# A change to a kernel

A Trainium2 kernel in raw Bass. Each change is traced through the code before it is run; then its result is given, and at the end why.

## The inputs

From the reference program:

~~~python
kernel_name = 'mk_flamingo_gated_d2_seqx_r4_34f6e3'
~~~

The reference program's inputs, by name, type and shape:

~~~text
x: float32 [4, 512, 512]
ctx_2048: float32 [4, 512, 512]
mask_BxSxS2_ff0: float32 [4, 512, 512]
g_xattn: float32 [2]
g_ffn: float32 [2]
L0_xattn_wq: float32 [512, 512]
L0_xattn_bq: float32 [512]
L0_xattn_wk: float32 [512, 512]
L0_xattn_bk: float32 [512]
L0_xattn_wv: float32 [512, 512]
L0_xattn_bv: float32 [512]
L0_xattn_wo: float32 [512, 512]
L0_xattn_bo: float32 [512]
L0_ffn_gate_up_packed: int32 [2816, 64]
L0_ffn_gate_up_scales: float16 [4, 2816]
L0_ffn_down_packed: int32 [512, 176]
L0_ffn_down_scales: float16 [11, 512]
L1_xattn_wq: float32 [512, 2048]
L1_xattn_wk: float32 [512, 512]
L1_xattn_wv: float32 [512, 512]
L1_xattn_wo: float32 [2048, 512]
L1_xattn_wk_ctx: float32 [512, 512]
L1_xattn_wv_ctx: float32 [512, 512]
L1_xattn_q_norm_w: float32 [128]
L1_xattn_k_norm_w: float32 [128]
L1_ffn_router_w: float32 [64, 512]
L1_ffn_w_gate: float32 [64, 512, 192]
L1_ffn_w_up: float32 [64, 512, 192]
L1_ffn_w_down: float32 [64, 192, 512]
~~~

## The kernel

This version passes the check below. Parts that the changes do not touch are left out, as marked.

~~~python
from contextlib import ExitStack
import numpy as np
import concourse.bass as bass
from concourse import mybir
ALU = mybir.AluOpType
ACT = mybir.ActivationFunctionType
AX = mybir.AxisListType
F32 = mybir.dt.float32
F32R = mybir.dt.float32r
BF16 = mybir.dt.bfloat16
F16 = mybir.dt.float16
I32 = mybir.dt.int32
U32 = mybir.dt.uint32
P = 128
B = 4
S = 512
D = 512
KC = D // P
NT = S // P
T = B * S
TILES = T // P
# ... lines 22 to 25 left out
        self.eng, self.sem, self.n = eng, sem, 0
    def restart(self):
        self.eng.sem_clear(self.sem)
        self.n = 0
# ... lines 30 to 33 left out
def wait_apart(eng, begun, sem, value):
    eng.wait_ge(begun, 1)
    eng.wait_ge(sem, value)
# ... lines 37 to 39 left out
def clear_all(eng, sems):
    numbers = sorted(sem.num for sem in sems)
    while numbers:
        first = numbers[0]
        run = [n for i, n in enumerate(numbers) if n == first + i]
        eng.sem_clear(range(first, first + len(run)))
        numbers = numbers[len(run):]
class Stage:
# ... lines 48 to 50 left out
        self.nc, self.ctx, self.name, self.sems = nc, ctx, name, []
    def sb(self, name, shape, dt):
        return self.ctx.enter_context(self.nc.sbuf_tensor(f"{self.name}_{name}", shape, dt))
    def ps(self, name, shape, dt):
        return self.ctx.enter_context(self.nc.psum_tensor(f"{self.name}_{name}", shape, dt))
    def sem(self, name):
        made = self.nc.semaphore(f"{self.name}_{name}")
        if any(word in name for word in self.OF_DMAS):
            self.kept.append(made)
            return made.__enter__()
        self.sems.append(self.ctx.enter_context(made))
        return self.sems[-1]
    def clear(self):
        def share(eng, k):
            quarter = -(-len(self.sems) // 4)
            clear_all(eng, self.sems[k * quarter:(k + 1) * quarter])
        with self.nc.Block() as block:
            @block.sync
            def _(sp):
                share(sp, 0)
            @block.scalar
            def _(act):
                share(act, 1)
            @block.vector
            def _(dve):
                share(dve, 2)
            @block.gpsimd
            def _(pool):
                share(pool, 3)
def rows(ap):
    return ap.rearrange("(t p) n -> p t n", p=P)
def row_of(ap, n, width):
    return bass.AP(tensor=ap.tensor, offset=ap.offset + n, ap=[[0, P], [1, width]])
def mm3(pe, out, lhsT, rhs, first, last, **kw):
    (lh, ll), (rh, rl) = lhsT, rhs
    pe.matmul(out, ll, rh, start=first, stop=False, **kw)
    pe.matmul(out, lh, rl, start=False, stop=False, **kw)
    return pe.matmul(out, lh, rh, start=False, stop=last, **kw)
# ... lines 89 to 104 left out
    step(dve.tensor_scalar(m["scaled"][:], x, m["sinv"][:], 127.0, ALU.mult, ALU.min))
    step(dve.tensor_scalar(m["scaled"][:], m["scaled"][:], -127.0, ROUND, ALU.max, ALU.add))
    return dve.tensor_scalar(out, m["scaled"][:], ROUND, None, ALU.subtract)
def constants(st, nc):
    c = {"ident": st.sb("ident", [P, P], F32), "identb": st.sb("identb", [P, P], BF16),
         "ones": st.sb("ones", [P, P], F32), "mhalf": st.sb("mhalf", [P, 1], F32)}
    return c
def make_constants(pool, c, made):
    pool.memset(c["ident"][:], 0.0).then_inc(made, 1)
    pool.memset(c["ones"][:], 1.0).then_inc(made, 1)
    pool.memset(c["mhalf"][:], -0.5).then_inc(made, 1)
    pool.wait_ge(made, 3)
    pool.affine_select(out=c["ident"][:], in_=c["ident"][:], compare_op=ALU.not_equal, fill=1.0, base=0,
                       pattern=[[-1, P]], channel_multiplier=1).then_inc(made, 1)
    pool.wait_ge(made, 4)
    pool.tensor_copy(c["identb"][:], c["ident"][:]).then_inc(made, 1)
CONSTS = 5
def layer0_attention(nc, d, x_out):
    with ExitStack() as ctx:
        st = Stage(nc, ctx, "a0")
        sb, ps, sem = st.sb, st.ps, st.sem
        c = constants(st, nc)
        gate = sb("gate", [P, 1], F32)
# ... lines 128 to 148 left out
        m["scaled"] = sb("scaled", [P, D], F32)
# ... lines 150 to 160 left out
        prob = sb("prob", [P, 4, S], F32)
        probT = sb("probT", [P, 2, 4 * P], F32)
        nmax = sb("nmax", [P, 4], F32)
        rsum = sb("rsum", [P, H0], F32)
        rinv = sb("rinv", [P, H0], F32)
        o = sb("o", [P, D], F32)
        qo = sb("qo", [P, D], BF16)
        oT = sb("oT", [P, KC, P], BF16)
        score, probT_ps, o_ps = bank[0:4], bank[4:6], bank[6]
# ... lines 170 to 177 left out
        batch_stored, begun = sem("batch_stored"), sem("begun")
        q_stacked = (q_stacked, sem("q_stacked_odd"))
        mask_loaded = (mask_loaded, sem("mask_loaded_odd"))
        x_src = d["x"].rearrange("b (t p) n -> b p t n", p=P)
        mask_src = d["mask"].rearrange("b (t p) n -> (b t) p n", p=P)
        ctxT_src = d["ctxT"].rearrange("b (k p) s -> b p k s", p=P)
        x_dst = x_out.rearrange("(g p) n -> g p n", p=P)
# ... lines 185 to 293 left out
                            def turn(h):
                                pe.wait_ge(expd, h + 1)
                                if h >= 2:
                                    pe.wait_ge((copied_dve, copied_act)[h % 2], h // 2)
                                for l in range(NT):
                                    mm = pe.transpose(probT_ps[h % 2][:, l * P:l * P + P],
                                                      prob[:, h % 4, l * P:l * P + P], c["ident"][:])
                                mm.then_inc(turned, 1)
                            def weigh(h):
                                pe.wait_ge((copied_dve, copied_act)[h % 2], h // 2 + 1)
                                for l in range(NT):
                                    mm = pe.matmul(o_ps[:, h * D0:h * D0 + D0], probT[:, h % 2, l * P:l * P + P],
                                                   v[:, l, h * D0:h * D0 + D0], start=(l == 0), stop=(l == NT - 1))
                                mm.then_inc(summed, 1)
# ... lines 308 to 344 left out
                        dve.tensor_scalar(diag[:], c["ident"][:], m["s"][:], None, ALU.mult).then_inc(x_quant, 1)
# ... lines 346 to 399 left out
        st = Stage(nc, ctx, "w0")
        sb, sem = st.sb, st.sem
        nat = [sb(f"nat{i}", [P, KC, D], F32) for i in range(2)]
        full = [sb(f"full{i}", [P, KC, D], F32) for i in range(2)]
# ... lines 404 to 406 left out
        amax, scale, inv = (sb(n, [P, 2, KC], F32) for n in ("amax", "scale", "inv"))
        diag = sb("diag", [P, KC, P], F32)
        loaded, made, rounded, turned, copied, spread, spread_out, split_hi, split_lo, step_dve, gated = (
            sem(n) for n in "loaded made rounded turned copied spread spread_out split_hi split_lo step_dve gated".split())
# ... lines 411 to 413 left out
            def _(sp):
                for to, of in ((nat[0], "L0_wq"), (nat[1], "L0_wo"), (full[0], "L0_wkT"), (full[1], "L0_wvT")):
                    sp.dma_start(to[:], d[of].rearrange("(k p) n -> p k n", p=P)).then_inc(loaded, 16)
                sp.dma_start(bq[:], d["L0_bq"].rearrange("(p k) -> p k", p=P)).then_inc(loaded, 16)
                sp.dma_start(bk[:], d["L0_bk"].rearrange("(p k) -> p k", p=P)).then_inc(loaded, 16)
                sp.dma_start(bv_row[:], row_of(d["L0_bv"], 0, D)).then_inc(loaded, 16)
                sp.dma_start(bo_row[:], row_of(d["L0_bo"], 0, D)).then_inc(loaded, 16)
                sp.dma_start(gate[:], row_of(d["g_xattn"], 0, 1)).then_inc(loaded, 16)
            @block.gpsimd
            def _(pool):
                make_constants(pool, c, made)
            @block.scalar
            def _(act):
                act.wait_ge(loaded, 16 * LOADS)
                act.activation(gate[:], gate[:], ACT.Tanh).then_inc(gated, 1)
                act.activation(wk[0][:], full[0][:], ACT.Copy).then_inc(split_hi, 1)
                act.activation(wv[0][:], full[1][:], ACT.Copy).then_inc(split_hi, 1)
# ... lines 431 to 461 left out
                    ds = dve.tensor_scalar(diag[:, j], c["ident"][:], scale[:, 1, j:j + 1], None, ALU.mult)
# ... lines 463 to 478 left out
SUB = 2
# ... lines 480 to 482 left out
        st = Stage(nc, ctx, "f4")
        sb, sem = st.sb, st.sem
# ... lines 485 to 491 left out
        scale = [sb(f"scale{i}", [P, I0], F16) for i in range(2)]
        code, sign = sb("code", [P, I0], I32), sb("sign", [P, I0], I32)
        over4, over6, size, half = (sb(n, [P, I0], BF16) for n in ("over4", "over6", "size", "half"))
        full = [sb(f"full{i}", [P, I0], F32) for i in range(2)]
        shift = sb("shift", [P, 1], I32)
        loaded = [sem("loaded0"), sem("loaded1")]
        shift_loaded, used, dequantised, split_hi, split_lo, step_dve = (
            sem(n) for n in "shift_loaded used dequantised split_hi split_lo step_dve".split())
# ... lines 500 to 514 left out
            def _(act):
                for n, (*_, w, to) in enumerate(work):
                    act.wait_ge(dequantised, n + 1)
                    act.activation(to[0], full[n % 2][:, 0:w], ACT.Copy).then_inc(split_hi, 1)
# ... lines 519 to 550 left out
        st = Stage(nc, ctx, "f0")
        sb, ps, sem = st.sb, st.ps, st.sem
# ... lines 553 to 556 left out
        gate = sb("gate", [P, 1], F32)
# ... lines 558 to 570 left out
        gu_ps, xT_ps, y_ps = bank[0:4], bank[4:6], bank[6:8]
# ... lines 572 to 575 left out
        loaded = [sem("loaded0"), sem("loaded1")]
        stored = [sem("stored0"), sem("stored1")]
        of_round = (normed, x_turned, x_hi, x_lo, gu_done, tanhed, h_made, h_hi, h_lo, y_done, squared,
                    var_ready, rstd_ready, ms_ready, rms_ready, y_used)
        x_src = x_in.rearrange("(n t p) d -> n p t d", p=P, t=SUB)
        x_dst = x_out.rearrange("(n t p) d -> n p t d", p=P, t=SUB)
# ... lines 582 to 646 left out
                    def turn(u):
                        for t in range(SUB):
                            pe.wait_ge(normed, u * SUB + t + 1)
                            for k in range(KC):
                                mm = pe.transpose(xT_ps[t][:, k * P:k * P + P], xn[:, t, k * P:k * P + P], c["ident"][:])
                            mm.then_inc(x_turned, 1)
# ... lines 653 to 740 left out
H1 = 16
G1 = 4
HD = 128
CTX = S
M1 = CTX + S
QK_EPS = 1e-6
SCALE1 = float(1.0 / np.sqrt(HD))
Q_CHUNKS = H1 * HD // 512
K_SELF, V_SELF, K_CTX, V_CTX = Q_CHUNKS, Q_CHUNKS + 1, Q_CHUNKS + 2, Q_CHUNKS + 3
CHUNKS = Q_CHUNKS + 4
TURNED = Q_CHUNKS + 2
def layer1_projections(nc, d, x_in, scr):
    with ExitStack() as ctx:
        st = Stage(nc, ctx, "p1")
        sb, ps, sem = st.sb, st.ps, st.sem
# ... lines 756 to 773 left out
        turned = [sb(f"turned{i}", [P, TURNED, 512], F32R) for i in range(2)]
        vs = [sb(f"vs{i}", [P, 2, 512], F32R) for i in range(2)]
        bank = [ps(f"bank{i}", [P, 512], F32) for i in range(8)]
        pr_ps, t_ps, x_ps = bank[0:4], bank[4:6], bank[6]
# ... lines 778 to 781 left out
        of_round = [s[n] for n in ("normed x_turned x_hi x_lo c_hi c_lo produced squared summed_sq ms_ready rms_ready "
                                   "rotated added scaled turned_ps t_hi t_lo v_hi v_lo var_ready rstd_ready chunk_free").split()]
        x_src = x_in.rearrange("(g p) d -> g p d", p=P)
# ... lines 785 to 787 left out
        with nc.Block() as block:
            @block.sync
            def _(sp):
                with sp.Fori(0, B) as b:
                    with sp.Fori(0, NT) as t:
                        g = b * NT + t
                        pass_wait(sp, s["passed_sp"], s["in_used"], g + 1)
                        sp.dma_start(x[:], x_src[g]).then_inc(s["x_loaded"], 16)
                        sp.dma_start(cx[:], ctxT_src[b, t]).then_inc(s["c_loaded"], 16)
# ... lines 797 to 812 left out
                                pool.tensor_tensor(roped[:, n % 2], cosed[:, n % 2], rot[:, n % 2], ALU.add).then_inc(s["added"], 1)
# ... lines 814 to 858 left out
            def _(pe):
                pe.wait_ge(s["consts_made"], CONSTS)
                with pe.Fori(0, B) as b:
                    with pe.Fori(0, NT) as t:
# ... lines 863 to 866 left out
                        def turn(n):
# ... lines 868 to 900 left out
            def _(dve):
                step = Chain(dve, s["step_dve"])
                dve.sem_inc(s["round_done"], 1)
                dve.sem_inc(s["in_used"], 1)
                with dve.Fori(0, B) as b:
                    with dve.Fori(0, NT) as t:
# ... lines 907 to 922 left out
                        for n, ch in enumerate(order):
                            dve.wait_ge(s["produced"], n + 1)
                            src = pr_ps[n % 4][:]
# ... lines 926 to 956 left out
                                    dve.tensor_tensor(rop, rop, r, ALU.mult).then_inc(s["scaled"], 1)
                            else:
# ... lines 959 to 961 left out
                                dve.sem_inc(s["chunk_free"], 1)
                                dve.wait_ge(s["rms_ready"], n_t + 1)
                                dve.tensor_tensor(rop, rop, r, ALU.mult).then_inc(s["scaled"], 1)
# ... lines 965 to 969 left out
                        dve.wait_ge(s["t_lo"], TURNED)
                        step(dve.tensor_copy(r_out[:], rr[:, 0:Q_CHUNKS]))
                        clear_all(dve, of_round)
                        dve.sem_inc(s["out_ready"], 1)
                        dve.sem_inc(s["round_done"], 1)
        st.clear()
def split_layer1_weights(nc, d, w, cosw, sinw, kw):
    with ExitStack() as ctx:
        st = Stage(nc, ctx, "w1")
        sb, sem = st.sb, st.sem
        full = [sb(f"full{i}", [P, KC, 512], F32) for i in range(2)]
        nw = sb("nw", [P, 2, HD], F32)
        nwr = sb("nwr", [P, 2, HD], F32)
        cos, sin = sb("cos", [P, NT, HD], F32), sb("sin", [P, NT, HD], F32)
        loaded = [sem("loaded0"), sem("loaded1")]
        tables_loaded, split_hi, split_lo = (sem(n) for n in "tables_loaded split_hi split_lo".split())
        src = [(d["L1_wq"], q * 512) for q in range(Q_CHUNKS)] + [
            (d[n], 0) for n in ("L1_wk", "L1_wv", "L1_wk_ctx", "L1_wv_ctx")]
        with nc.Block() as block:
            @block.sync
            def _(sp):
                for to, of in ((cos, "cos"), (sin, "sin")):
                    sp.dma_start(to[:], d[of].rearrange("(t p) n -> p t n", p=P)).then_inc(tables_loaded, 16)
                for i, n in enumerate(("L1_q_norm", "L1_k_norm")):
                    sp.dma_start(nw[:, i], row_of(d[n], 0, HD)).then_inc(tables_loaded, 16)
                    half = HD // 2
                    sp.dma_start(nwr[:, i, 0:half], row_of(d[n], half, half)).then_inc(tables_loaded, 16)
                    sp.dma_start(nwr[:, i, half:], row_of(d[n], 0, half)).then_inc(tables_loaded, 16)
                for n, (a, col) in enumerate(src):
                    if n >= 2:
                        sp.wait_ge(split_lo, n - 1)
                    sp.dma_start(full[n % 2][:], a.rearrange("(k p) n -> p k n", p=P)[:, :, col:col + 512]).then_inc(loaded[n % 2], 16)
            @block.scalar
            def _(act):
                for n in range(CHUNKS):
                    act.wait_ge(loaded[n % 2], 16 * (n // 2 + 1))
                    act.activation(w[0][:, n], full[n % 2][:], ACT.Copy).then_inc(split_hi, 1)
            @block.vector
            def _(dve):
                dve.wait_ge(tables_loaded, 8 * 16)
                dve.tensor_copy(kw[:], nw[:, 1])
                for i in range(2):
                    for table, by, to in ((cos, nw, cosw), (sin, nwr, sinw)):
                        dve.tensor_tensor(to[:, i], table[:], by[:, i:i + 1].to_broadcast([P, NT, HD]), ALU.mult)
                for n in range(CHUNKS):
                    dve.wait_ge(split_hi, n + 1)
                    dve.tensor_tensor(w[1][:, n], full[n % 2][:], w[0][:, n].bitcast(F32), ALU.subtract).then_inc(split_lo, 1)
        st.clear()
def layer1_scratch(nc):
    def pair(name, shape):
        return [nc.dram_tensor(f"{name}_{p}", shape, F32, kind="Internal").ap() for p in ("hi", "lo")]
    return {"q": pair("l1_q", (B, NT, P, Q_CHUNKS, 512)), "k": pair("l1_k", (B, P, G1, M1)),
# ... lines 1022 to 1027 stand in the diff
        sb, ps, sem = st.sb, st.ps, st.sem
        c = constants(st, nc)
# ... lines 1030 to 1291 stand in the diff
CAP = P
ROW = D + E
OUT_ROWS = T + CAP
def route(nc, d, x_in, table, out, slots):
    with ExitStack() as ctx:
        st = Stage(nc, ctx, "r1")
        sb, ps, sem = st.sb, st.ps, st.sem
        c = constants(st, nc)
        gate = sb("gate", [P, 1], F32)
        wr = sb("wr", [P, KC, E], F32)
        mhalf4 = sb("mhalf4", [P, NT], F32)
        rank = sb("rank", [P, NT], F32)
        slot_no = sb("slot_no", [E, CAP], F32)
        zeros = sb("zeros", [P, ROW], F32)
        x = [sb(f"x{i}", [P, NT, D], F32) for i in range(2)]
        tab = [sb(f"tab{i}", [P, NT, ROW], F32) for i in range(2)]
        stats, mv = sb("stats", [P, NT, 6], F32), sb("mv", [P, NT, 2], F32)
        ve, rstd = sb("ve", [P, NT], F32), sb("rstd", [P, NT], F32)
        xT = sb("xT", [P, KC, NT * P], F32)
        nmax, total, inv, gs = (sb(n, [P, NT], F32) for n in ("nmax", "total", "inv", "gs"))
        ex, score, left, key = (sb(n, [P, NT, E], F32) for n in ("ex", "score", "left", "key"))
# ... lines 1313 to 1316 left out
        x_ps = [ps(f"x_ps{i}", [P, D], F32) for i in range(NT)]
        logit_ps = ps("logit_ps", [P, NT, E], F32)
        key_ps = ps("key_ps", [E, NT * P], F32)
        slot_ps = ps("slot_ps", [P, E], F32)
        names = ("consts_made consts_loaded gated zero_stored round_done var_ready rstd_ready normed x_turned x_copied "
                 "logits_done maxed expd tab_ready keyed key_turned key_copied firsts_ready slots_turned slots_ready step_dve "
                 "passed_dve passed_sp")
        s = {n: sem(n) for n in names.split()}
        loaded = [sem("loaded0"), sem("loaded1")]
        stored = [sem("stored0"), sem("stored1")]
        of_round = [s[n] for n in ("var_ready rstd_ready normed x_turned x_copied logits_done maxed expd tab_ready "
                                   "keyed key_turned key_copied").split()]
        x_src = x_in[0:T].rearrange("(b t p) d -> b p t d", p=P, t=NT)
        t_dst = table[0:T].rearrange("(b t p) d -> b p t d", p=P, t=NT)
        with nc.Block() as block:
            @block.sync
            def _(sp):
                for to, of in ((wr[:], d["router_wT"].rearrange("(k p) e -> p k e", p=P)), (rank[:], d["rank"]),
                               (slot_no[:], bass.AP(tensor=d["slot_no"].tensor, offset=0, ap=[[0, E], [1, CAP]])),
                               (gate[:], row_of(d["g_ffn"], 1, 1))):
                    sp.dma_start(to, of).then_inc(s["consts_loaded"], 16)
                sp.wait_ge(s["consts_made"], CONSTS + 2)
                sp.dma_start(table[T:], zeros[:]).then_inc(s["zero_stored"], 16)
                sp.dma_start(out[T:], zeros[:, 0:D]).then_inc(s["zero_stored"], 16)
                with sp.Fori(0, B // 2) as n:
                    for u in range(2):
                        sp.dma_start(x[u][:], x_src[n * 2 + u]).then_inc(loaded[u], 16)
                    for u in range(2):
                        sp.wait_ge(s["tab_ready"], u + 1)
                        sp.dma_start(t_dst[n * 2 + u], tab[u][:]).then_inc(stored[u], 16)
                    pass_wait(sp, s["passed_sp"], s["round_done"], n + 1)
# ... lines 1348 to 1360 left out
            def _(act):
                act.wait_ge(s["consts_loaded"], 64)
                act.activation(gate[:], gate[:], ACT.Tanh).then_inc(s["gated"], 1)
                with act.Fori(0, B // 2) as n:
                    for u in range(2):
# ... lines 1366 to 1370 left out
                        for t in range(NT):
                            act.activation(ex[:, t], logit_ps[:, t], ACT.Exp, bias=nmax[:, t:t + 1],
                                           accum_out=total[:, t:t + 1]).then_inc(s["expd"], 1)
# ... lines 1374 to 1425 left out
                        dve.tensor_scalar(nmax[:], nmax[:], -1.0, None, ALU.mult).then_inc(s["maxed"], 1)
# ... lines 1427 to 1435 left out
                        dve.tensor_reduce(total[:], best[:], AX.X, ALU.add).then_inc(s["step_dve"], 1)
# ... lines 1437 to 1453 left out
                    dve.sem_inc(s["round_done"], 1)
# ... lines 1455 to 1469 left out
def experts(nc, d, table, out, slots):
    with ExitStack() as ctx:
        st = Stage(nc, ctx, "e1")
        sb, ps, sem = st.sb, st.ps, st.sem
# ... lines 1474 to 1484 left out
        y_ps = [ps(f"y_ps{i}", [P, D], F32) for i in range(2)]
# ... lines 1486 to 1492 left out
        with nc.Block() as block:
# ... lines 1494 to 1542 left out
            def _(pe):
                pe.wait_ge(s["consts_made"], CONSTS)
                def turn(i):
                    for k in range(KC):
                        mm = pe.transpose(x_ps[i % 2][:, k * P:k * P + P], xg[i][:, k * P:k * P + P], c["ident"][:])
                    mm.then_inc(s["x_turned"], 1)
# ... lines 1549 to 1570 left out
                dve.sem_inc(s["scaled"], 2)
# ... lines 1572 to 1599 left out
    heads = layer1_scratch(nc)
# ... lines 1601 to 1644 left out
~~~

## The check

Each version is built for the chip and then run in the instruction-level simulator with its race detector on. The run must end, and the outputs must be finite and agree with the reference within bounds. A version can fail by a data race, a semaphore race, a deadlock, NaN or inf, wrong values, a read of memory that it has not written, or a refusal by the build. The simulator fills memory that was never written with NaN and refuses most reads of bytes that still belong to an earlier tile.

## Change 1, to the kernel above

~~~diff
--- before.py
+++ after.py
@@ -1022,6 +1022,9 @@
             "v": pair("l1_v", (B, P, M1 // P, 512)),
             "r": nc.dram_tensor("l1_r", (B, NT, P, Q_CHUNKS, 4), F32, kind="Internal").ap()}
 BIG = -1e30
+HEADS1 = TILES * H1
+PAIRS1 = HEADS1 // 2
+AHEAD1 = 3
 def layer1_attention(nc, d, x_in, scr, x_out):
     with ExitStack() as ctx:
         st = Stage(nc, ctx, "a1")
@@ -1030,262 +1033,290 @@
         gate = sb("gate", [P, 1], F32)
         future = sb("future", [P, P], BF16)
         wo = [sb(f"wo{i}", [P, H1, D], F32R) for i in range(2)]
-        split_output_weight(nc, d, c, wo, future, gate)
+        raw = sb("raw", [P, 3, D], F32)
         kT = [sb(f"kT{i}", [P, G1, M1], F32R) for i in range(2)]
         v = [sb(f"v{i}", [P, M1 // P, 512], F32R) for i in range(2)]
-        qT = [[sb(f"qT{u}{i}", [P, H1, P], F32R) for i in range(2)] for u in range(2)]
+        qT = [sb(f"qT{i}", [P, 3, 4, P], F32R) for i in range(2)]
         r = sb("r", [P, 2, H1], F32)
         rs = sb("rs", [P, 2, H1], F32)
         x = sb("x", [P, 2, D], F32)
-        prob = sb("prob", [P, 2, M1], F32)
-        probT = [sb(f"probT{i}", [P, 2, M1], F32R) for i in range(2)]
-        mx, nb = sb("mx", [P, 2], F32), sb("nb", [P, 2], F32)
-        rsum, rinv = sb("rsum", [P, H1], F32), sb("rinv", [P, H1], F32)
-        o = sb("o", [P, H1 * HD], F32)
+        prob = sb("prob", [P, 4, M1], F32)
+        probT = [sb(f"probT{i}", [P, 2, M1 // P, 2, P], F32R) for i in range(2)]
+        oT = [sb(f"oT{i}", [P, 2, 2, P], F32R) for i in range(2)]
+        mx, nb, rsum, rinv = (sb(n, [P, 4], F32) for n in ("mx", "nb", "rsum", "rinv"))
         s_ps = ps("s_ps", [P, 2, M1], F32)
-        t_ps = ps("t_ps", [P, M1], F32)
-        o_ps = ps("o_ps", [P, 2, 512], F32)
-        oT = [a.rearrange("p a m -> p (a m)") for a in (probT[0][:], probT[1][:])]
-        names = ("scored maxed expd turned t_hi t_lo summed o_out scaled o_turned oT_hi oT_lo projected added "
-                 "k_loaded v_loaded round_done begun stored x_ready step_dve")
+        t_ps = [ps(f"t_ps{i}", [P, 512], F32) for i in range(2)]
+        o_ps = ps("o_ps", [P, 512], F32)
+        y_ps = ps("y_ps", [P, 512], F32)
+        names = ("consts_made gate_loaded gated wo_hi wo_lo scaled scored maxed expd inverted weighted turned t_hi t_lo "
+                 "summed o_hi o_lo projected added step_dve")
         s = {n: sem(n) for n in names.split()}
-        q_loaded = [sem("q_loaded0"), sem("q_loaded1")]
-        of_round = [s[n] for n in "scored maxed expd turned t_hi t_lo summed o_out scaled projected added".split()]
+        q_loaded = [sem(f"q_loaded{i}") for i in range(3)]
+        k_loaded = [sem(f"k_loaded{i}") for i in range(G1)]
+        v_loaded = [sem(f"v_loaded{i}") for i in range(G1)]
+        x_loaded = [sem(f"x_loaded{i}") for i in range(2)]
+        wo_loaded = [sem(f"wo_loaded{i}") for i in range(3)]
+        x_stored = [sem(f"x_stored{i}") for i in range(2)]
         x_src = x_in.rearrange("(g p) d -> g p d", p=P)
         x_dst = x_out[0:T].rearrange("(g p) d -> g p d", p=P)
-        HEADS = NT * H1
-        steps = []
-        for t in range(NT):
-            steps += [("head", t, h) for h in range(H1)] + [("o", t, 0), ("o", t, 1)]
-        heads = [k for k, (kind, *_ ) in enumerate(steps) if kind == "head"]
-        head_no = {k: n for n, k in enumerate(heads)}
-        def width(t):
-            return CTX + (t + 1) * P
+        def blocks(k):
+            return CTX // P + k // H1 % NT + 1
+        def width(k):
+            return blocks(k) * P
+        def group(k):
+            return k % H1 // (H1 // G1)
         with nc.Block() as block:
             @block.sync
             def _(sp):
-                sp.sem_inc(s["begun"], 1)
-                with sp.Fori(0, B) as b:
-                    wait_apart(sp, s["begun"], s["round_done"], b + 1)
+                def load_q(quad):
+                    tile, slot = quad // 4, quad % 3
                     for i in range(2):
-                        sp.dma_start(kT[i][:].bitcast(F32), scr["k"][i][b]).then_inc(s["k_loaded"], 16)
-                    def load_q(t):
-                        u = t % 2
-                        for i in range(2):
-                            sp.dma_start(qT[u][i][:].rearrange("p (c h) n -> p c (h n)", h=4).bitcast(F32),
-                                         scr["q"][i][b, t]).then_inc(q_loaded[u], 16)
-                        sp.dma_start(r[:, u].rearrange("p (c h) -> p c h", h=4), scr["r"][b, t]).then_inc(q_loaded[u], 16)
-                        sp.dma_start(x[:, u], x_src[b * NT + t]).then_inc(q_loaded[u], 16)
-                    load_q(0)
+                        sp.dma_start(qT[i][:, slot].rearrange("p h n -> p (h n)").bitcast(F32),
+                                     scr["q"][i][tile // NT, tile % NT][:, quad % 4]).then_inc(q_loaded[slot], 16)
+                def load_k(b, g):
                     for i in range(2):
-                        sp.dma_start(v[i][:].bitcast(F32), scr["v"][i][b]).then_inc(s["v_loaded"], 16)
-                    load_q(1)
-                    for t in range(NT):
-                        wait_apart(sp, s["begun"], s["x_ready"], b * NT + (t + 1))
-                        sp.dma_start(x_dst[b * NT + t], x[:, t % 2]).then_inc(s["stored"], 16)
-                        if t + 2 < NT:
-                            wait_apart(sp, s["begun"], s["stored"], b * (NT * 16) + (t + 1) * 16)
-                            load_q(t + 2)
+                        sp.dma_start(kT[i][:, g].bitcast(F32), scr["k"][i][b][:, g]).then_inc(k_loaded[g], 16)
+                def load_v(b, g):
+                    for i in range(2):
+                        sp.dma_start(v[i][:, :, g * P:g * P + P].bitcast(F32),
+                                     scr["v"][i][b][:, :, g * P:g * P + P]).then_inc(v_loaded[g], 16)
+                def load_x(tile):
+                    u = tile % 2
+                    sp.dma_start(r[:, u].rearrange("p (c h) -> p c h", h=4),
+                                 scr["r"][tile // NT, tile % NT]).then_inc(x_loaded[u], 16)
+                    sp.dma_start(x[:, u], x_src[tile]).then_inc(x_loaded[u], 16)
+                def load_wo(h):
+                    if h >= 3:
+                        sp.wait_ge(s["wo_lo"], h - 2)
+                    sp.dma_start(raw[:, h % 3], d["L1_wo"][h * P:h * P + P]).then_inc(wo_loaded[h % 3], 16)
+                load_q(0)
+                load_k(0, 0)
+                load_x(0)
+                load_v(0, 0)
+                load_q(1)
+                load_k(0, 1)
+                sp.dma_start(gate[:], row_of(d["g_xattn"], 1, 1)).then_inc(s["gate_loaded"], 16)
+                for h in range(3):
+                    load_wo(h)
+                load_v(0, 1)
+                load_q(2)
+                load_k(0, 2)
+                load_v(0, 2)
+                load_k(0, 3)
+                load_v(0, 3)
+                load_x(1)
+                for h in range(3, H1):
+                    load_wo(h)
+                for quad in range(TILES * 4):
+                    tile, g = quad // 4, quad % 4
+                    b = tile // NT
+                    if quad and (quad - 1) // 4 % NT == NT - 1 and (quad - 1) // 16 + 1 < B:
+                        sp.wait_ge(s["summed"], 2 * quad)
+                        load_v((quad - 1) // 16 + 1, (quad - 1) % 4)
+                    sp.wait_ge(s["scored"], 4 * quad + 4)
+                    if quad + 3 < TILES * 4:
+                        load_q(quad + 3)
+                    if tile % NT == NT - 1 and b + 1 < B:
+                        load_k(b + 1, g)
+                    if g == 2 and tile:
+                        sp.wait_ge(s["added"], tile)
+                        sp.dma_start(x_dst[tile - 1], x[:, (tile - 1) % 2]).then_inc(x_stored[(tile - 1) % 2], 16)
+                        if tile + 1 < TILES:
+                            sp.wait_ge(x_stored[(tile - 1) % 2], 16 * ((tile - 1) // 2 + 1))
+                            load_x(tile + 1)
+                sp.wait_ge(s["added"], TILES)
+                sp.dma_start(x_dst[TILES - 1], x[:, (TILES - 1) % 2]).then_inc(x_stored[(TILES - 1) % 2], 16)
+                for u in range(2):
+                    sp.wait_ge(x_stored[u], 16 * (TILES // 2))
             @block.gpsimd
             def _(pool):
-                pass
+                make_constants(pool, c, s["consts_made"])
+                pool.memset(future[:], 0.0).then_inc(s["consts_made"], 1)
+                pool.wait_ge(s["consts_made"], CONSTS + 1)
+                pool.affine_select(out=future[:], in_=future[:], compare_op=ALU.is_ge, fill=BIG, base=0,
+                                   pattern=[[-1, P]], channel_multiplier=1).then_inc(s["consts_made"], 1)
+                for k in range(HEADS1):
+                    w = width(k)
+                    pool.wait_ge(s["inverted"], k + 1)
+                    pool.tensor_scalar(prob[:, k % 4, 0:w], prob[:, k % 4, 0:w], rinv[:, k % 4:k % 4 + 1], 1.0,
+                                       ALU.mult, ALU.mult).then_inc(s["weighted"], 1)
             @block.scalar
             def _(act):
-                with act.Fori(0, B) as b:
-                    def exp(k):
-                        _, t, h = steps[k]
-                        n = head_no[k]
-                        w = width(t)
-                        act.wait_ge(s["maxed"], n + 1)
-                        if n >= 2:
-                            act.wait_ge(s["turned"], heads[n - 2] + 1)
-                        act.activation(prob[:, n % 2, 0:w], s_ps[:, n % 2, 0:w], ACT.Exp, bias=nb[:, n % 2:n % 2 + 1],
-                                       scale=rs[:, t % 2, h:h + 1], accum_out=rsum[:, h:h + 1]).then_inc(s["expd"], 1)
-                    def hi(k):
-                        kind, t, _ = steps[k]
-                        w = width(t) if kind == "head" else M1
-                        act.wait_ge(s["turned"], k + 1)
-                        if k >= 2:
-                            act.wait_ge(s["summed"], k - 1)
-                        act.activation(probT[0][:, k % 2, 0:w], t_ps[:, 0:w], ACT.Copy).then_inc(s["t_hi"], 1)
-                    for k in range(len(steps) + 1):
-                        if k < len(steps) and steps[k][0] == "head":
-                            exp(k)
-                        if k:
-                            hi(k - 1)
-                    act.wait_ge(s["round_done"], b + 2)
+                def exp(k):
+                    if k >= HEADS1:
+                        return
+                    w, u, h = width(k), k // H1 % 2, k % H1
+                    act.wait_ge(s["maxed"], k + 1)
+                    if k >= 4:
+                        act.wait_ge(s["turned"], 2 * (k - 4) + 2)
+                    act.activation(prob[:, k % 4, 0:w], s_ps[:, k % 2, 0:w], ACT.Exp, bias=nb[:, k % 4:k % 4 + 1],
+                                   scale=rs[:, u, h:h + 1], accum_out=rsum[:, k % 4:k % 4 + 1]).then_inc(s["expd"], 1)
+                def hi(k):
+                    pair = k // 2
+                    for i, n in ((0, 4), (1, blocks(k) - 4)):
+                        act.wait_ge(s["turned"], 2 * k + i + 1)
+                        if pair >= 2:
+                            act.wait_ge(s["summed"], pair - 1)
+                        act.activation(probT[0][:, pair % 2, i * 4:i * 4 + n, k % 2],
+                                       t_ps[i][:, 0:n * P].rearrange("p (m n) -> p m n", n=P), ACT.Copy).then_inc(s["t_hi"], 1)
+                def out_hi(pair):
+                    act.wait_ge(s["summed"], pair + 1)
+                    if pair >= 2:
+                        act.wait_ge(s["projected"], 2 * (pair - 2) + 2)
+                    act.activation(oT[0][:, pair % 2].rearrange("p h n -> p (h n)"), o_ps[:, 0:2 * P], ACT.Copy).then_inc(s["o_hi"], 1)
+                def weight_hi(h):
+                    act.wait_ge(wo_loaded[h % 3], 16 * (h // 3 + 1))
+                    act.activation(wo[0][:, h], raw[:, h % 3], ACT.Copy).then_inc(s["wo_hi"], 1)
+                act.wait_ge(s["gate_loaded"], 16)
+                act.activation(gate[:], gate[:], ACT.Tanh).then_inc(s["gated"], 1)
+                exp(0)
+                exp(1)
+                for k in range(HEADS1 + 2):
+                    if k < HEADS1:
+                        hi(k)
+                    if k % 2 and k >= 3:
+                        out_hi(k // 2 - 1)
+                    exp(k + 2)
+                    if k < H1:
+                        weight_hi(k)
             @block.tensor
             def _(pe):
-                with pe.Fori(0, B) as b:
-                    pe.wait_ge(s["k_loaded"], b * 32 + 32)
-                    def score(n):
-                        if n >= HEADS:
-                            return
-                        _, t, h = steps[heads[n]]
-                        if h == 0:
-                            pe.wait_ge(q_loaded[t % 2], b * 128 + (t // 2 + 1) * 64)
-                        if n >= 2:
-                            pe.wait_ge(s["expd"], n - 1)
-                        q = [a[:, h] for a in qT[t % 2]]
-                        g = h // (H1 // G1)
-                        mm3(pe, s_ps[:, n % 2, 0:CTX], q, [a[:, g, 0:CTX] for a in kT], True, True)
-                        w = width(t)
-                        q_hi, q_lo = q
-                        k_hi, k_lo = [a[:, g, CTX:w] for a in kT]
-                        own = s_ps[:, n % 2, CTX:w]
-                        pe.matmul(own, q_lo, k_hi, start=True, stop=False)
-                        pe.matmul(s_ps[:, n % 2, w - P:w], c["identb"][:], future[:], start=False, stop=False,
-                                  skip_group_check=True)
-                        pe.matmul(own, q_hi, k_lo, start=False, stop=False)
-                        pe.matmul(own, q_hi, k_hi, start=False, stop=True).then_inc(s["scored"], 1)
-                    def turn(k):
-                        kind, t, h = steps[k]
+                pe.wait_ge(s["consts_made"], CONSTS + 2)
+                def score(k):
+                    if k >= HEADS1:
+                        return
+                    quad, g, w = k // 4, group(k), width(k)
+                    if k % 4 == 0:
+                        pe.wait_ge(q_loaded[quad % 3], 32 * (quad // 3 + 1))
+                        if k // H1 % NT == 0:
+                            pe.wait_ge(k_loaded[g], 32 * (k // (NT * H1) + 1))
+                    if k >= 2:
+                        pe.wait_ge(s["expd"], k - 1)
+                    q_hi, q_lo = [a[:, quad % 3, k % 4] for a in qT]
+                    mm3(pe, s_ps[:, k % 2, 0:CTX], (q_hi, q_lo), [a[:, g, 0:CTX] for a in kT], True, True)
+                    k_hi, k_lo = [a[:, g, CTX:w] for a in kT]
+                    own = s_ps[:, k % 2, CTX:w]
+                    pe.matmul(own, q_lo, k_hi, start=True, stop=False)
+                    pe.matmul(s_ps[:, k % 2, w - P:w], c["identb"][:], future[:], start=False, stop=False,
+                              skip_group_check=True)
+                    pe.matmul(own, q_hi, k_lo, start=False, stop=False)
+                    pe.matmul(own, q_hi, k_hi, start=False, stop=True).then_inc(s["scored"], 1)
+                def turn(k):
+                    pe.wait_ge(s["weighted"], k + 1)
+                    for i, n in ((0, 4), (1, blocks(k) - 4)):
                         if k:
-                            pe.wait_ge(s["t_lo"], k)
-                        if kind == "head":
-                            n = head_no[k]
-                            pe.wait_ge(s["expd"], n + 1)
-                            src = [prob[:, n % 2, m * P:m * P + P] for m in range(width(t) // P)]
-                        else:
-                            pe.wait_ge(s["scaled"], t * 4 + (h + 1) * 2)
-                            src = [o[:, (h * 8 + m) * P:(h * 8 + m + 1) * P] for m in range(8)]
-                        for m, a in enumerate(src):
-                            mm = pe.transpose(t_ps[:, m * P:m * P + P], a, c["ident"][:])
+                            pe.wait_ge(s["t_lo"], 2 * (k - 1) + i + 1)
+                        for m in range(n):
+                            mm = pe.transpose(t_ps[i][:, m * P:m * P + P], prob[:, k % 4, (i * 4 + m) * P:(i * 4 + m + 1) * P],
+                                              c["ident"][:])
                         mm.then_inc(s["turned"], 1)
-                    def weigh(k):
-                        kind, t, h = steps[k]
-                        if k == 0:
-                            pe.wait_ge(s["v_loaded"], b * 32 + 32)
-                        pe.wait_ge(s["t_hi"], k + 1)
-                        pe.wait_ge(s["t_lo"], k + 1)
-                        if kind == "head":
-                            quad = t * 4 + h // 4
-                            slot = quad + t
-                            g = h // (H1 // G1)
-                            if h % 4 == 0 and slot >= 2:
-                                pe.wait_ge(s["o_out"], slot - 1)
-                            blocks = width(t) // P
-                            for m in range(blocks):
-                                mm = mm3(pe, o_ps[:, slot % 2, (h % 4) * P:(h % 4) * P + P],
-                                         [a[:, k % 2, m * P:m * P + P] for a in probT],
-                                         [a[:, m, g * P:g * P + P] for a in v], m == 0, m == blocks - 1)
-                        else:
-                            slot = t * 5 + 4
-                            if h == 0:
-                                pe.wait_ge(s["o_out"], slot - 1)
-                            for m in range(8):
-                                mm = mm3(pe, o_ps[:, slot % 2], [a[:, k % 2, m * P:m * P + P] for a in probT],
-                                         [a[:, h * 8 + m] for a in wo], h == 0 and m == 0, h == 1 and m == 7)
+                def weigh(pair, part):
+                    k, g = 2 * pair, group(2 * pair)
+                    n = blocks(k)
+                    if part == 0:
+                        if pair % 2 == 0 and k // H1 % NT == 0:
+                            pe.wait_ge(v_loaded[g], 32 * (k // (NT * H1) + 1))
+                        pe.wait_ge(s["t_hi"], 2 * k + 4)
+                        pe.wait_ge(s["t_lo"], 2 * k + 4)
+                        if pair:
+                            pe.wait_ge(s["o_lo"], pair)
+                    for m in (range(0, n // 2) if part == 0 else range(n // 2, n)):
+                        mm = mm3(pe, o_ps[:, 0:2 * P], [a[:, m, g * P:g * P + P] for a in v],
+                                 [a[:, pair % 2, m].rearrange("p h n -> p (h n)") for a in probT], m == 0, m == n - 1)
+                    if part:
                         mm.then_inc(s["summed"], 1)
-                    score(0)
-                    score(1)
-                    n = 2
-                    for k in range(len(steps)):
+                def project(pair, i):
+                    k = 2 * pair + i
+                    h = k % H1
+                    if k < H1:
+                        pe.wait_ge(s["wo_lo"], k + 1)
+                    if i == 0:
+                        pe.wait_ge(s["o_lo"], pair + 1)
+                    if h == 0 and k >= H1:
+                        pe.wait_ge(s["added"], k // H1)
+                    mm3(pe, y_ps[:], [a[:, pair % 2, i] for a in oT], [a[:, h] for a in wo], h == 0, h == H1 - 1
+                        ).then_inc(s["projected"], 1)
+                for k in range(AHEAD1):
+                    score(k)
+                for k in range(HEADS1 + 4):
+                    if k < HEADS1:
                         turn(k)
-                        if steps[k][0] == "head":
-                            score(n)
-                            n += 1
-                        if k:
-                            weigh(k - 1)
-                    weigh(len(steps) - 1)
-                    pe.wait_ge(s["round_done"], b + 2)
+                    weighed, projected = k // 2 - 1, k // 2 - 2
+                    if k % 2 == 0:
+                        if projected >= 0:
+                            project(projected, 0)
+                        if 0 <= weighed < PAIRS1:
+                            weigh(weighed, 0)
+                        score(k + AHEAD1)
+                    else:
+                        if 0 <= weighed < PAIRS1:
+                            weigh(weighed, 1)
+                        score(k + AHEAD1)
+                        if projected >= 0:
+                            project(projected, 1)
             @block.vector
             def _(dve):
                 step = Chain(dve, s["step_dve"])
-                dve.sem_inc(s["round_done"], 1)
-                with dve.Fori(0, B) as b:
-                    step.restart()
-                    def most(n):
-                        if n >= HEADS:
-                            return
-                        _, t, h = steps[heads[n]]
-                        u = t % 2
-                        if h == 0:
-                            dve.wait_ge(q_loaded[u], b * 128 + (t // 2 + 1) * 64)
-                            step(dve.tensor_scalar(rs[:, u], r[:, u], SCALE1, None, ALU.mult))
-                        dve.wait_ge(s["scored"], n + 1)
-                        if n >= 2:
-                            dve.wait_ge(s["expd"], n - 1)
-                        w = width(t)
-                        step(dve.tensor_reduce(mx[:, n % 2:n % 2 + 1], s_ps[:, n % 2, 0:w], AX.X, ALU.max))
-                        dve.tensor_scalar(nb[:, n % 2:n % 2 + 1], mx[:, n % 2:n % 2 + 1], rs[:, u, h:h + 1], -1.0,
-                                          ALU.mult, ALU.mult).then_inc(s["maxed"], 1)
-                    def lo(k):
-                        kind, t, _ = steps[k]
-                        w = width(t) if kind == "head" else M1
-                        dve.wait_ge(s["t_hi"], k + 1)
-                        dve.tensor_tensor(probT[1][:, k % 2, 0:w], t_ps[:, 0:w], probT[0][:, k % 2, 0:w].bitcast(F32),
+                def most(k):
+                    if k >= HEADS1:
+                        return
+                    tile, h, w = k // H1, k % H1, width(k)
+                    u = tile % 2
+                    if h == 0:
+                        dve.wait_ge(x_loaded[u], 32 * (tile // 2 + 1))
+                        if k:
+                            dve.wait_ge(s["expd"], k - H1)
+                        step(dve.tensor_scalar(rs[:, u], r[:, u], SCALE1, None, ALU.mult))
+                    dve.wait_ge(s["scored"], k + 1)
+                    if k >= 4:
+                        dve.wait_ge(s["expd"], k - 3)
+                    step(dve.tensor_reduce(mx[:, k % 4:k % 4 + 1], s_ps[:, k % 2, 0:w], AX.X, ALU.max))
+                    dve.tensor_scalar(nb[:, k % 4:k % 4 + 1], mx[:, k % 4:k % 4 + 1], rs[:, u, h:h + 1], -1.0,
+                                      ALU.mult, ALU.mult).then_inc(s["maxed"], 1)
+                def invert(k):
+                    if k >= HEADS1:
+                        return
+                    dve.wait_ge(s["expd"], k + 1)
+                    if k >= 4:
+                        dve.wait_ge(s["weighted"], k - 3)
+                    dve.reciprocal(rinv[:, k % 4:k % 4 + 1], rsum[:, k % 4:k % 4 + 1]).then_inc(s["inverted"], 1)
+                def lo(k):
+                    pair = k // 2
+                    for i, n in ((0, 4), (1, blocks(k) - 4)):
+                        dve.wait_ge(s["t_hi"], 2 * k + i + 1)
+                        dve.tensor_tensor(probT[1][:, pair % 2, i * 4:i * 4 + n, k % 2],
+                                          t_ps[i][:, 0:n * P].rearrange("p (m n) -> p m n", n=P),
+                                          probT[0][:, pair % 2, i * 4:i * 4 + n, k % 2].bitcast(F32),
                                           ALU.subtract).then_inc(s["t_lo"], 1)
-                    def out(t, quad):
-                        slot = t * 5 + quad
-                        last = t * (H1 + 2) + quad * 4 + 3
-                        dve.wait_ge(s["summed"], last + 1)
-                        step(dve.reciprocal(rinv[:, quad * 4:quad * 4 + 4], rsum[:, quad * 4:quad * 4 + 4]))
-                        dve.tensor_tensor(o[:, quad * 512:quad * 512 + 512].rearrange("p (h e) -> p h e", h=4),
-                                          o_ps[:, slot % 2].rearrange("p (h e) -> p h e", h=4),
-                                          rinv[:, quad * 4:quad * 4 + 4].rearrange("p (h e) -> p h e", e=1).to_broadcast([P, 4, HD]),
-                                          ALU.mult).then_inc(s["scaled"], 1)
-                        dve.wait_ge(s["scaled"], t * 4 + quad + 1)
-                        dve.sem_inc(s["o_out"], 1)
-                    def add(t):
-                        slot = t * 5 + 4
-                        dve.wait_ge(s["summed"], (t + 1) * (H1 + 2))
-                        step(dve.scalar_tensor_tensor(x[:, t % 2], o_ps[:, slot % 2], gate[:], x[:, t % 2], ALU.mult, ALU.add))
-                        dve.sem_inc(s["o_out"], 1)
-                        dve.sem_inc(s["x_ready"], 1)
-                    most(0)
-                    n = 1
-                    for k in range(len(steps)):
-                        if n < HEADS and (steps[k][0] == "head"):
-                            most(n)
-                            n += 1
-                        if k >= 2:
-                            kind, t, h = steps[k - 2]
-                            if kind == "head" and h % 4 == 3:
-                                out(t, h // 4)
-                            if kind == "o" and h == 1:
-                                add(t)
+                def out_lo(pair):
+                    dve.wait_ge(s["o_hi"], pair + 1)
+                    dve.tensor_tensor(oT[1][:, pair % 2].rearrange("p h n -> p (h n)"), o_ps[:, 0:2 * P],
+                                      oT[0][:, pair % 2].rearrange("p h n -> p (h n)").bitcast(F32),
+                                      ALU.subtract).then_inc(s["o_lo"], 1)
+                def weight_lo(h):
+                    dve.wait_ge(s["wo_hi"], h + 1)
+                    dve.tensor_tensor(wo[1][:, h], raw[:, h % 3], wo[0][:, h].bitcast(F32),
+                                      ALU.subtract).then_inc(s["wo_lo"], 1)
+                def add(tile):
+                    dve.wait_ge(s["projected"], (tile + 1) * H1)
+                    dve.scalar_tensor_tensor(x[:, tile % 2], y_ps[:], gate[:], x[:, tile % 2], ALU.mult, ALU.add).then_inc(s["added"], 1)
+                for k in range(AHEAD1):
+                    most(k)
+                invert(0)
+                invert(1)
+                dve.wait_ge(s["gated"], 1)
+                for k in range(HEADS1 + 5):
+                    tile = (k - 4) // H1 - 1
+                    if (k - 4) % H1 == 0 and tile >= 0:
+                        add(tile)
+                    if k < HEADS1:
                         lo(k)
-                    add(NT - 1)
-                    clear_all(dve, of_round)
-                    dve.wait_ge(s["stored"], b * (NT * 16) + NT * 16)
-                    dve.sem_inc(s["round_done"], 1)
-        st.clear()
-def split_output_weight(nc, d, c, wo, future, gate):
-    with ExitStack() as ctx:
-        st = Stage(nc, ctx, "wo1")
-        sb, sem = st.sb, st.sem
-        full = [sb(f"full{i}", [P, 4, D], F32) for i in range(2)]
-        loaded = [sem("loaded0"), sem("loaded1")]
-        gate_loaded, gated, split_hi, split_lo, made, filled = (sem(n) for n in "gate_loaded gated split_hi split_lo made filled".split())
-        with nc.Block() as block:
-            @block.sync
-            def _(sp):
-                sp.dma_start(gate[:], row_of(d["g_xattn"], 1, 1)).then_inc(gate_loaded, 16)
-                for n in range(4):
-                    if n >= 2:
-                        sp.wait_ge(split_lo, n - 1)
-                    sp.dma_start(full[n % 2][:], d["L1_wo"].rearrange("(h p) n -> p h n", p=P)[:, n * 4:n * 4 + 4]).then_inc(loaded[n % 2], 16)
-            @block.gpsimd
-            def _(pool):
-                make_constants(pool, c, made)
-                pool.memset(future[:], 0.0).then_inc(filled, 1)
-                pool.wait_ge(filled, 1)
-                pool.affine_select(out=future[:], in_=future[:], compare_op=ALU.is_ge, fill=BIG, base=0,
-                                   pattern=[[-1, P]], channel_multiplier=1).then_inc(filled, 1)
-            @block.scalar
-            def _(act):
-                act.wait_ge(gate_loaded, 16)
-                act.activation(gate[:], gate[:], ACT.Tanh).then_inc(gated, 1)
-                for n in range(4):
-                    act.wait_ge(loaded[n % 2], 16 * (n // 2 + 1))
-                    act.activation(wo[0][:, n * 4:n * 4 + 4], full[n % 2][:], ACT.Copy).then_inc(split_hi, 1)
-            @block.vector
-            def _(dve):
-                for n in range(4):
-                    dve.wait_ge(split_hi, n + 1)
-                    dve.tensor_tensor(wo[1][:, n * 4:n * 4 + 4], full[n % 2][:], wo[0][:, n * 4:n * 4 + 4].bitcast(F32),
-                                      ALU.subtract).then_inc(split_lo, 1)
+                    if k % 2 and 3 <= k < HEADS1 + 2:
+                        out_lo(k // 2 - 1)
+                    most(k + AHEAD1)
+                    invert(k + 2)
+                    if k < H1:
+                        weight_lo(k)
         st.clear()
 E = 64
 TOP = 8
~~~

### Trace

1. The hunks in order.
 - Constants: `HEADS1` = 16·16 = 256, `PAIRS1` = 128, `AHEAD1` = 3.
 - Buffers: `raw` [P,3,D] replaces the separate weight stage. `qT` becomes three quad slots, `prob` four slots, `probT` two pair slots; `oT` is its own buffer. PSUM holds `s_ps`, two `t_ps`, `o_ps`, `y_ps`.
 - Semaphores: per-slot `q_loaded`, `k_loaded`, `v_loaded`, `x_loaded`, `wo_loaded`, `x_stored`; no clears between rounds.
 - sync: unrolled loads with `load_wo` up front, then a loop over 64 quads.
 - gpsimd: constants, `future`, normalising `prob`.
 - scalar: `exp`, `hi`, `out_hi`, `weight_hi`.
 - tensor: `score`, `turn`, `weigh`, `project`.
 - vector: `most`, `invert`, `lo`, `out_lo`, `weight_lo`, `add`.
 - `split_output_weight` is deleted.

2. Space. PSUM: `s_ps` 8 KiB (4 banks), `t_ps` 2, `o_ps` 1, `y_ps` 1, which makes exactly 8. SBUF in KiB: wo 64, raw 6, kT 32, v 32, qT 12, x 4, prob 16, probT 32, oT 4 = 202, or 206848 bytes. Small ones: r 128, rs 128, ident 512, identb 256, ones 512, mhalf 4, gate 4, future 256, four statistics of 16 = 64, giving 1864. Total 208712 against about 208 KiB (the usable size in the Trainium skill's SBUF page). It fits, barring outer tensors in lines left out.

3. Constants. `make_constants` gives 5, the memset 6, `affine_select` 7. Pool waits for `CONSTS + 1` = 6 before the select, and PE waits for 7. Both `ident` and `future` are written before any read.

4. Is a score bank overwritten early? `score(2)` reuses slot 0 and waits `expd` ≥ 1. `exp(0)` waited `maxed` ≥ 1, after DVE's reduction. Slot 0 spans banks 0 and 1, slot 1 banks 2 and 3, so the next score meets no reader. Closed by `pe.wait_ge(s["expd"], k - 1)`.

5. Is `prob` reused safely? `exp(4)` waits `turned` ≥ 2, which is both halves of head 0; that turn waited `weighted` ≥ 1, and Pool waited `inverted` ≥ 1. So `rsum` and `rinv` of head 0 have been read. `nb[:, 0]` at head 4 waits `expd` ≥ 1. `rs` at k = 32 waits `expd` ≥ 16, covering all heads of tile 0. These hold.

6. Are pairs consistent? For pair 0, `weigh(0, 0)` at k = 2 waits `t_hi` ≥ 4 and `t_lo` ≥ 4, two parts of two heads. n = 5, so part 0 covers m = 0,1 and part 1 m = 2,3,4. Only m = 0 starts the bank, and scores between the parts write other banks, so accumulated bits survive. Output [head dim, 2·128 queries] matches `oT` as lhsT for `project`. `hi(4)` waits `summed` ≥ 1 before reusing `probT` slot 0. Pool's operands all lie in SBUF.

7. Do the tails agree? PE runs k to 259, with `project(127, 1)` at 259. DVE runs to 260, where tile = 256//16 - 1 = 15. At k = 20 DVE runs `add(0)`, waiting `projected` ≥ 16, reached in PE's iteration 19. Counts meet.

8. Sync queue, first trips. It issues `load_q(0)`, `load_q(1)`, `load_q(2)`, the K, V and x loads and `load_wo(0..2)`. Then comes
 `for h in range(3, H1): load_wo(h)`
 with `sp.wait_ge(s["wo_lo"], h - 2)`. Only after h = 15 does the quad loop begin, and `load_q(3)` is issued there at quad 0. Question: is quad 3 needed before all sixteen weight rows have been split?

9. Who needs quad 3: `score(12)`, since 12 // 4 = 3. Its slot is 3 % 3 = 0, and it waits `q_loaded[0]` ≥ 32·(3 // 3 + 1) = 64. `load_q(0)` supplies two DMAs of 16, or 32. The other 32 come only from `load_q(3)`. PE calls `score(k + AHEAD1)` each iteration, so `score(12)` belongs to iteration 9, issued after `turn(9)` and `weigh(3, 1)`. PE is in program order here and cannot pass the wait.

10. What the weight loads need. `load_wo(11)` waits `wo_lo` ≥ 9, supplied by `weight_lo(8)` at the end of DVE iteration 8. Iteration 8 itself needs `most(11)`, hence `scored` ≥ 12, head 11 of quad 2, whose data is loaded. So that one passes. `load_wo(12)` waits `wo_lo` ≥ 10, supplied by `weight_lo(9)`.

11. DVE iteration 9 in order: `lo(9)`, `out_lo(3)`, `most(12)`, `invert(11)`, `weight_lo(9)`. `most(12)` waits `scored` ≥ 13. Scores 0 to 11 give 12; the thirteenth is `score(12)`. So `weight_lo(9)` stands behind `most(12)`, `most(12)` behind `score(12)`, `score(12)` behind `load_q(3)`, `load_q(3)` behind `load_wo(12)`, and `load_wo(12)` behind `weight_lo(9)`. The cycle is closed.

12. Could another supplier break it? `wo_lo` is incremented only in `weight_lo`, once per call. ACT's `weight_hi(9)` increments `wo_hi` alone. `load_q` is called on sync only, at 0, 1, 2 and in the quad loop. Nothing in the cycle depends on timing: with instant DMAs the values stop at `wo_lo` = 9, `scored` = 12, `q_loaded[0]` = 32.

13. Remaining places. In the quad loop, `load_k(b + 1, g)` follows `scored` ≥ 4·quad + 4 of the last tile of the batch; `load_v` follows `summed` ≥ 2·quad; `load_x(tile + 1)` follows the add and the completed store. None shows a race, and none is reached in any case.

14. Forecast. No build fault, race or unwritten read appears on the printed lines before head 12 of tile 0. The ring of four waits across SP, DVE and PE is certain on every schedule, so layer 1 attention should stop there, with the engines waiting for ever.

Verdict before the run: it deadlocks (chance of passing: 3 in 100).

### Result

The version deadlocked.

~~~text
DeadlockException: Deadlock detected!
simulate(): machine quiescent with 17 timeline(s) still parked — deadlock:
  core 0 I-16343: parked on SemWait { wait: SyncWait { sync_type: semaphore, id: 229, ant_name: Some("a1_scored"), wait_mode: sem_ge_imm, wait_value: Some(13), wait_reg: None }, receive_overhead_ns: 11 }
  core 0 I-4237: parked on SemWait { wait: SyncWait { sync_type: semaphore, id: 227, ant_name: Some("a1_wo_lo"), wait_mode: sem_ge_imm, wait_value: Some(10), wait_reg: None }, receive_overhead_ns: 0 }
  core 0 I-4605: parked on SemWait { wait: SyncWait { sync_type: semaphore, id: 232, ant_name: Some("a1_inverted"), wait_mode: sem_ge_imm, wait_value: Some(12), wait_reg: None }, receive_overhead_ns: 35 }
[cut]
~~~

## Trying a fix

Steps 8 to 11 found this ring. `a1_wo_lo` at 10 is SP inside `load_wo(12)`; `a1_scored` at 13 is DVE inside `most(12)`; `a1_inverted` at 12 is Pool at head 11, behind that DVE wait. The list is cut before PE's wait.

~~~diff
--- before.py
+++ after.py
@@ -1106,6 +1106,4 @@
                 load_v(0, 3)
                 load_x(1)
-                for h in range(3, H1):
-                    load_wo(h)
                 for quad in range(TILES * 4):
                     tile, g = quad // 4, quad % 4
@@ -1117,4 +1115,6 @@
                     if quad + 3 < TILES * 4:
                         load_q(quad + 3)
+                    for h in range(4 * quad + 3, min(4 * quad + 7, H1)):
+                        load_wo(h)
                     if tile % NT == NT - 1 and b + 1 < B:
                         load_k(b + 1, g)
~~~

Quad 0 now issues `load_q(3)` and then rows 3 to 6; later quads bring rows 7 to 15. Row 4·quad + 6 needs `most(4 * quad + 6)`, whose query quad is already loaded. The next `scored` wait needs rows only up to 4·quad + 2, so no new ring appears. Space and increment counts stay unchanged. The remaining risk is a race or numerical fault after head 12, which the deadlock hid; the printed waits cover every slot reuse. Chance of passing: 87 in 100.

The patched version passed the check.

The run ends and its outputs agree with the reference, so the ring is gone; the patched version was not run on a chip. The patch cures the fault by moving the waits for weight rows among the query loads. It gives up the start of rows 3 to 15 before the quad loop: each now also stands behind a `scored` wait. The weight split stays inside attention, as the change set out to do. Speed was not timed.

## Why change 1 failed

The deciding rule is in the code: each queue meets its waits in order, and the increment that would release each wait of the ring lies behind another. Before the change, `split_output_weight` ran as a stage of its own, where `split_lo` depended on no head. A chip would hang too. The Trainium skill's page on debugging hangs names unsatisfiable semaphore waits as a cause.

The trace in hindsight. Steps 8 to 11 decided it, and they hold.

Step 14 is false in "The ring of four waits across SP, DVE and PE": it has three semaphore waits, `wo_lo` ≥ 10 on SP, `scored` ≥ 13 on DVE and `q_loaded[0]` ≥ 64 on PE. The cause is unaffected.

Step 2 left open outer tensors in left-out lines. The build produced a program that ran, so space is settled. The patched version's pass bears out, in the simulator, steps 3 to 7 and what step 13 says of races.

To carry over. When a prologue of loads on one queue contains waits on consumer progress, check for each of them that the consumer can reach the count using only loads issued before that wait. Here, count which head `weight_lo` stands behind against the three quads already loaded.
